# A change to a kernel

A Trainium2 kernel in raw Bass. Each change is traced through the code before it is run; then its result is given, and at the end why.

## The inputs

The reference program's inputs, by name, type and shape:

~~~text
x: float32 [16, 32, 128]
ctx_768: float32 [16, 512, 96]
L0_xattn_W_d2v: float32 [128, 96]
L0_xattn_b_d2v: float32 [128]
L0_xattn_W_img: float32 [128, 128]
L0_xattn_b_img: float32 [128]
L0_xattn_W_txt: float32 [128, 128]
L0_xattn_b_txt: float32 [128]
L0_xattn_W_att0: float32 [64, 128]
L0_xattn_b_att0: float32 [64]
L0_xattn_W_att1: float32 [64, 128]
L0_xattn_b_att1: float32 [64]
L0_xattn_W_f1: float32 [512, 256]
L0_xattn_b_f1: float32 [512]
L0_xattn_W_f2: float32 [128, 512]
L0_xattn_b_f2: float32 [128]
L0_attn_W_q: float32 [128, 128]
L0_attn_W_k: float32 [32, 128]
L0_attn_W_v: float32 [32, 128]
L0_attn_W_o: float32 [128, 128]
L0_ffn_gate_w1: float32 [128, 128]
L0_ffn_gate_b1: float32 [128]
L0_ffn_gate_w2: float32 [8, 128]
L0_ffn_gate_b2: float32 [8]
L0_ffn_W1: float32 [512, 128]
L0_ffn_b1: float32 [512]
L0_ffn_W2: float32 [128, 512]
L0_ffn_b2: float32 [128]
L0_ffn_TW1: float32 [8, 512, 128]
L0_ffn_Tb1: float32 [8, 512]
L0_ffn_TW2: float32 [8, 128, 512]
L0_ffn_Tb2: float32 [8, 128]
L1_xattn_Wq: float32 [128, 128]
L1_xattn_bq: float32 [128]
L1_xattn_Wk: float32 [96, 128]
L1_xattn_bk: float32 [128]
L1_xattn_Wv: float32 [96, 128]
L1_xattn_bv: float32 [128]
L1_xattn_Wo: float32 [128, 128]
L1_xattn_bo: float32 [128]
L1_attn_Wq: float32 [128, 128]
L1_attn_bq: float32 [128]
L1_attn_Wk: float32 [128, 128]
L1_attn_bk: float32 [128]
L1_attn_Wv: float32 [128, 128]
L1_attn_bv: float32 [128]
L1_attn_Wm: float32 [128, 128]
L1_attn_bm: float32 [128]
L1_ffn_w_freq_real: float32 [128, 128]
L1_ffn_w_freq_imag: float32 [128, 128]
L1_ffn_bias: float32 [128]
~~~

## The kernel

This version passes the check below. Parts that the changes do not touch are left out, as marked.

~~~python
import numpy as np
import concourse.bass as bass
from concourse import mybir
from contextlib import ExitStack
B, S, D = 16, 32, 128
P, DC = 512, 96
N = B * S
T = N // 128
CP = B * P
NCH = CP // 512
FF = 512
FC = FF // 128
E = 8
E1 = E + 1
H, HD = 16, 8
R = 4
LN_EPS = 1e-5
HEAD_SCALE = float(HD) ** -0.5
OFFSET = 1152.0
MAGIC = 1.5 * 2.0 ** 23 + 0x6400 + 128
ROUND = 1.5 * 2.0 ** 23
F16_TOP = 2048.0
MAX_FACTOR = 1024.0
MAX_FACTOR_PAIR = float(np.full(2, MAX_FACTOR, np.float16).view(np.float32)[0])
CLIP = 10000.0
X_COLS = {"d2v": (0, 128), "img": (128, 128), "txt": (256, 128), "att0": (384, 64),
          "att1": (448, 64), "f1": (512, 1024), "f2": (1536, 512)}
X_COUNT = [DC * D, D * D, D * D, D * 64, D * 64, 2 * D * FF, FF * D]
A_NAMES = ["q0", "k0", "v0", "o0", "gate1", "wo", "q1", "k1", "v1", "m1", "wr", "wi", "wk", "wv"]
A_COL = {n: 128 * i for i, n in enumerate(A_NAMES)}
A_WQR = 128 * len(A_NAMES)
A_G2 = A_WQR + 512
A_END = A_G2 + E
C_ID, C_COS, C_SIN = 0, 128, 192
C_HM, C_RM, C_MK0, C_MK1 = 256, 260, 264, 392
C_DC, C_DS, C_DCN, C_DSN, C_CNT = 520, 648, 776, 904, 1032
C_END = 1040
K_D2V, K_IMG, K_ATT, K_F1, K_G1, K_Z = 0, 1, 2, 3, 7, 8
K_BK, K_BV, K_BQR = 9, 10, 11
K_Q1, K_K1, K_V1 = 15, 16, 17
K_B1, K_TB1 = 18, 22
K_END = K_TB1 + FC * E
R_TXT, R_A0, R_A1, R_F2, R_BO, R_BM, R_FB, R_B2, R_G2 = (128 * i for i in range(9))
R_BQ = R_G2 + E
R_END = R_BQ + 128
Y_BANK = ((6, 7, 0), (1, 2, 3))
def perceiver(nc, x_in, ctx_in, wx_in, wa_in, w1_in, w2_in, const_in, cols_in, rows_in, out):
    f32, bf16, f16 = mybir.dt.float32, mybir.dt.bfloat16, mybir.dt.float16
    ALU, ACT, AX = mybir.AluOpType, mybir.ActivationFunctionType, mybir.AxisListType.X
    ctx = ExitStack()
    with ctx:
        def sb(name, shape, dt=f32):
            return ctx.enter_context(nc.sbuf_tensor(name, shape, dt))
        def sem(name):
            return ctx.enter_context(nc.semaphore(name))
        cx = sb("cx", [128, CP])
        yq = sb("yq", [128, CP])
        big = sb("big", [128, 2, CP])
        w1 = sb("w1", [128, E1 * FF])
        wa = sb("wa", [128, A_END])
        sa = sb("sa", [128, 2048 + B * R * 36])
        tern = sb("tern", [128, 2048], bf16)
        cst = sb("cst", [128, C_END])
        cols = sb("cols", [128, K_END])
        rows = sb("rows", [128, R_END])
        ones = sb("ones", [128, 128])
        identh = sb("identh", [128, 128], f16)
        mparts = sb("mparts", [128, 2, R, 3], f16)
# ... lines 69 to 82 left out
        mhalf = sb("mhalf", [128, T])
        sm = sb("sm", [128, 464])
        diag = sb("diag", [128, 128])
        avg = sb("avg", [128, B])
# ... lines 87 to 98 left out
        PS = ctx.enter_context(nc.psum_tensor("PS", [128, 8, 512], f32))
        kv_off = xT[:, 0:128]
        wx = sa[:, 0:2048]
        ft = mix[:, 256:512].rearrange("p (a b) -> p a b", a=2)
        kexp = sa[:, 0:2048].rearrange("p (h n) -> p h n", h=4)
# ... lines 104 to 117 left out
        khl = yq[:, :].bitcast(f16).rearrange("p (two n) -> p two n", two=2)
        kst = big[:, :, :].rearrange("p a n -> p (a n)").bitcast(f16).rearrange("p (r n) -> p r n", r=R)
        ident = cst[:, C_ID:C_ID + 128]
        hm = cst[:, C_HM:C_HM + 4]
        rm = cst[:, C_RM:C_RM + 4]
        M_V, M_G, M_SI, M_INV = 0, 20, 30, 40
        M_ABS, M_WS, M_TH, M_NTH = 50, 58, 66, 74
        M_SC = 82
        M_NMX, M_DEN, M_RD = 96, 104, 112
        M_Z4, M_RD64 = 124, 128
        M_AL, M_BE, M_ES, M_BKS, M_BQS, M_QB = 192, 193, 194, 195, 196, 200
        M_ABC = 204
        M_MX = 208
        M_HM = 224
        M_MAG, M_WA = 250, 251
        M_SAM = 256
        M_BND = 320
        M_LO, M_HI = M_BND + 6, M_BND + 7
        M_NAN = 336
        S_BANK, ST_BANK, M_BANK, O_BANK = (0, 1, 2), (3, 4), 7, (5, 6)
        def s1(i, n=1):
            return sm[:, i:i + n]
        KEYS_AFTER_ROUND = (((2, 2), (3, 3)), ((6, 2), (7, 3), (8, 4), (9, 5)))
        KEYS_IN_FF = ((10, 4), (11, 6), (12, 0), (13, 1), (14, 2), (15, 3))
        VALUES = (tuple((c, c % 4) for c in range(8)),
                  tuple((c, 4 + (c - 8) % 3) for c in range(8, 11)),
                  tuple((c, 5 + c % 2) for c in range(11, NCH)))
        LAG_T, LAG_O, ROWS_AT = 8, 13, 2
        VALUE_STEPS = [(b, r) for b in range(3) for r in range(1, R)][:len(VALUES[2])]
        P_BANK = (4, 6)
        MIX_BANK = (6, 7, 4, 5)
        def pt(i):
            return pt8[:, i % 12, :] if i % 12 < 8 else pt4[:, i % 12 - 8, :]
        def head_queries(r, h):
            return qe[0:96, r, :, 32 * h:32 * h + 32]
        def split_queries(r):
            return qs16[0:96, r, :].rearrange("p (b q) -> p b q", q=S)
        def col(i, n=1):
            return cols[:, i:i + n]
        def row(i, n=128):
            return rows[:, i:i + n]
        def A(name, p=128):
            return wa[0:p, A_COL[name]:A_COL[name] + 128]
        def TW(name):
            c, n = X_COLS[name]
            return tern[:, c:c + n]
        names = ["ld_x", "ld_ones", "ld_wx", "ld_wa", "ld_w1", "ld_w2", "ld_cst", "ld_cols", "ld_rows", "ld_tb2", "kst_done",
                 "out_done", "consts", "casts", "wabs", "ws_ps", "ln_veps", "ln_rstd", "ln_out", "gm_diag", "gm_ps",
                 "ternary", "txt_q", "txt_tp", "txt_qT", "txt_ps", "fk_tok", "fk_tp", "fkT",
                 "scale_ready", "f2_scale", "vp_ev", "ft_ok", "ctx_sums", "clip_step", "flag_ok", "nan_ok", "quant_dve", "quant_act", "quant_pool", "ctx_mm", "ctx_ev",
                 "kv_off_ps", "kv_mm", "kv_ev", "sc_ps", "sc_max", "sc_exp", "sc_tp", "sc_tev", "sc_teva", "pv_ps", "pv_read",
                 "f1_in", "f1_tp", "f1_qT", "f1_ps", "f1_ev", "f2_qd", "f2_qa", "f2_ps", "x_up", "x_tile", "x_done", "k_plain", "k_evp",
                 "xt_ps", "xt_ev", "xrep_ok", "qk_ps", "q_ev", "k_evd", "k_eva", "v_ps", "v_ev", "vones", "sa_ps", "sa_sub", "sa_exp",
                 "sa_tp", "sa_tevd", "sa_teva", "sa_pv", "sa_o", "ot_ps", "ot_ev", "wo_ps",
                 "g_ps", "g_relu", "g_x", "g_bc_ps", "z_ready", "u_ps", "u_pre", "u_act", "y_ps", "y_used",
                 "kp_ps", "kp_h", "kp_l", "vp_ps", "bound_in", "bound_ps", "scales_ok", "root_in", "root",
                 "lq_ps", "lq_ev", "lq_low", "lq_e", "lq_e2", "lq_e3", "key_ones", "ls_ps", "ls_max", "ls_parts", "split", "sum_step", "ls_rows_ps", "ls_rows", "lt_raw", "lt_clipped",
                 "lt_ps", "lt_exp", "lo_ps", "den_sum", "nan_marks", "nan_max",
                 "ft_ps", "lin_ps", "lin_ok", "fin_ps", "dve_link", "act_link", "pool_link"]
        s = {n: sem(n) for n in names}
        ld_ws = [sem(f"ld_ws{e}") for e in range(1, E1)]
        ld_ctx = [sem(f"ld_ctx{i}") for i in range(8)]
        block = ctx.enter_context(nc.Block())
        def chunk(c):
            return slice(512 * c, 512 * c + 512)
        def tile(t):
            return slice(128 * t, 128 * t + 128)
        @block.sync
        def _(sp):
            sp.dma_start(x[:, :, :], x_in.rearrange("(t p) d -> p t d", p=128)).then_inc(s["ld_x"], 16)
            sp.dma_start(cst[:, :], const_in).then_inc(s["ld_cst"], 16)
            sp.dma_start(wx, wx_in).then_inc(s["ld_wx"], 16)
            sp.dma_start(cols[:, :], cols_in).then_inc(s["ld_cols"], 16)
            w = CP // 8
            sp.dma_start(cx[DC:DC + 1, :], ctx_in[DC:DC + 1, :]).then_inc(s["ld_ones"], 16)
            for i in range(8):
                sp.dma_start(cx[0:DC, i * w:(i + 1) * w], ctx_in[0:DC, i * w:(i + 1) * w]).then_inc(ld_ctx[i], 16)
            sp.dma_start(rows[:, :], rows_in[:, 0:R_END]).then_inc(s["ld_rows"], 16)
            sp.dma_start(wa[:, :], wa_in).then_inc(s["ld_wa"], 16)
            sp.dma_start(w1[:, 0:FF], w1_in[:, 0:FF]).then_inc(s["ld_w1"], 16)
            sp.wait_ge(s["f2_ps"], 1)
            sp.dma_start(tb2, rows_in[:, R_END:R_END + E * D]).then_inc(s["ld_tb2"], 16)
            sp.wait_ge(s["pv_ps"], 2 * T)
            sp.wait_ge(s["kp_h"], NCH)
            sp.wait_ge(s["kp_l"], NCH)
            for r in range(R):
                for part in range(3):
                    sp.dma_start(kst[32 * part:32 * part + 32, r, :],
                                 khl[32 * r:32 * r + 32, part % 2, :]).then_inc(s["kst_done"], 16)
            sp.wait_ge(s["kst_done"], 3 * R * 16)
            sp.dma_start(w2, w2_in.rearrange("p (c e d) -> p c e d", c=FC, e=E1)).then_inc(s["ld_w2"], 16)
            sp.wait_ge(s["sa_pv"], 1)
            for e in range(1, E1):
                sp.dma_start(w1[:, e * FF:(e + 1) * FF], w1_in[:, e * FF:(e + 1) * FF]).then_inc(ld_ws[e - 1], 16)
            for t in range(T):
                sp.wait_ge(s["x_done"], t + 1)
                sp.dma_start(out[128 * t:128 * t + 128, :], x[:, t, :]).then_inc(s["out_done"], 16)
            sp.wait_ge(s["out_done"], 16 * T)
        @block.gpsimd
        def _(pool):
            links = [0]
            def link(ins):
                links[0] += 1
                ins.then_inc(s["pool_link"], 1)
                pool.wait_ge(s["pool_link"], links[0])
            def rstd_of(n):
                pool.wait_ge(s["ln_veps"], n + 1)
                pool.tensor_tensor(rstd[:, :], veps[:, :], mhalf[:, :], ALU.pow).then_inc(s["ln_rstd"], 1)
            pool.memset(mhalf[:, :], -0.5)
            link(pool.memset(sm[:, :], 0.0))
            pool.memset(s1(M_MAG), MAGIC)
            pool.memset(s1(M_QB + 2), 0.5)
            pool.memset(noff[:, :], -OFFSET)
            pool.memset(ones[:, :], 1.0).then_inc(s["consts"], 1)
            rstd_of(0)
            pool.wait_ge(s["ld_cst"], 16)
            pool.tensor_copy(identb[:, :], ident)
            pool.tensor_copy(identh[:, :], ident)
            pool.tensor_copy(maskb[:, :, :], cst[:, C_MK0:C_MK0 + 256].rearrange("p (a b) -> p a b", a=2))\
                .then_inc(s["casts"], 1)
            def quantise(layer, src, pn):
                pool.wait_ge(s["scale_ready"], layer + 1)
                for c in range(1, NCH, 4):
                    pool.tensor_scalar(yq[0:pn, chunk(c)], src[0:pn, chunk(c)], sm[0:pn, M_INV + layer:M_INV + layer + 1],
                                       MAGIC, ALU.mult, ALU.add).then_inc(s["quant_pool"], 1)
            def last_keys_head(k):
                pool.wait_ge(s["k_plain"], k + 1)
                pool.tensor_scalar(kexp[:, 3, :], mix[:, :], hm[:, 3:4], 1.0, ALU.mult, ALU.mult).then_inc(s["k_evp"], 1)
            def value_ones(k):
                for b in range(B):
                    last = pool.tensor_copy(vexp[:, b, :, 32:36], rm.unsqueeze(1).broadcast_to([128, R, 4]))
                last.then_inc(s["vones"], 1)
            quantise(0, cx, DC)
            quantise(1, big[:, 0, :], 128)
            quantise(2, big[:, 0, :], 128)
            pool.wait_ge(s["root_in"], 1)
            pool.tensor_tensor(s1(M_QB + 1), s1(M_QB), s1(M_QB + 2), ALU.pow).then_inc(s["root"], 1)
            value_ones(0)
            rstd_of(1)
            last_keys_head(0)
            pool.wait_ge(s["pv_ps"], 2 * T)
            pool.wait_ge(s["k_evp"], 1)
            link(pool.memset(big[96:99, 0, :], MAX_FACTOR_PAIR))
            rstd_of(2)
            pool.wait_ge(s["ln_rstd"], 3)
            pool.memset(big[96:99, 1, :], MAX_FACTOR_PAIR).then_inc(s["key_ones"], 1)
            pool.wait_ge(s["key_ones"], 1)
            pool.wait_ge(s["u_ps"], FC)
            value_ones(1)
            rstd_of(3)
            for r in range(R):
                pool.wait_ge(s["lq_low"], r + 1)
                pool.tensor_scalar(head_queries(r, 3), split_queries(r), hm[0:96, 3:4], 1.0, ALU.mult, ALU.mult)\
                    .then_inc(s["lq_e3"], 1)
            rstd_of(4)
            last_keys_head(1)
            rstd_of(5)
        @block.scalar
        def _(act):
            links = [0]
            def link(ins):
                links[0] += 1
                ins.then_inc(s["act_link"], 1)
                act.wait_ge(s["act_link"], links[0])
            def affine(o, i, scale=1.0, bias=0.0, func=ACT.Identity, **kw):
                return nc.scalar.activation(o, i, func, bias=bias, scale=scale, **kw)
            act.wait_ge(s["ld_wx"], 16)
            act.wait_ge(s["consts"], 1)
            for n, (c, w) in enumerate(X_COLS.values()):
                last = nc.scalar.activation(big[:, 0, c:c + w], wx[:, c:c + w], ACT.Abs, accum_out=s1(M_ABS + n))
            last.then_inc(s["wabs"], 1)
            def quantise(layer, src, pn):
                act.wait_ge(s["scale_ready"], layer + 1)
                for c in range(3, NCH, 4):
                    affine(yq[0:pn, chunk(c)], src[0:pn, chunk(c)], scale=sm[0:pn, M_INV + layer:M_INV + layer + 1],
                           bias=sm[0:pn, M_MAG:M_MAG + 1]).then_inc(s["quant_act"], 1)
            def ctx_evacuate(layer, bias, with_sum=False):
                for c in range(NCH):
                    act.wait_ge(s["ctx_mm"], NCH * layer + c + 1)
                    kw = {"accum_out": avg[:, c:c + 1]} if with_sum else {}
                    affine(big[:, 0, chunk(c)], PS[:, c % 4, :], scale=s1(M_SC + layer), bias=bias, **kw)\
                        .then_inc(s["ctx_ev"], 1)
            act.wait_ge(s["ld_ones"], 16)
            for b in range(B):
                act.wait_ge(ld_ctx[b // 2], 16)
                last = affine(big[0:DC + 1, 1, chunk(b)], cx[0:DC + 1, chunk(b)], accum_out=csum[0:DC + 1, b:b + 1])
            last.then_inc(s["ctx_sums"], 1)
            quantise(0, cx, DC)
            act.wait_ge(s["ld_cols"], 16)
            ctx_evacuate(0, col(K_D2V))
            act.wait_ge(s["ld_wa"], 16)
            nc.scalar.activation(mix[:, 0:128], A("wk"), ACT.Abs)
            nc.scalar.activation(mix[:, 128:256].rearrange("p (r n) -> p r n", r=R),
                                 wa[:, A_WQR:A_WQR + 512].rearrange("p (r n) -> p r n", r=R)[:, :, 0:32],
                                 ACT.Square).then_inc(s["bound_in"], 1)
            act.wait_ge(s["ft_ps"], 1)
            nc.scalar.copy(ft[:, 0, :], PS[:, 4, 0:128])
            affine(ft[:, 1, :], PS[:, 4, 128:256], scale=-1.0).then_inc(s["ft_ok"], 1)
            act.wait_ge(s["txt_tp"], 1)
            nc.scalar.copy(qT[:, :], PS[:, 6, 0:256].bitcast(bf16)).then_inc(s["txt_qT"], 1)
            quantise(1, big[:, 0, :], 128)
            ctx_evacuate(1, col(K_IMG), True)
            act.wait_ge(s["lin_ps"], 1)
            nc.scalar.copy(lin[:, :], PS[:, 6, 384:512]).then_inc(s["lin_ok"], 1)
            quantise(2, big[:, 0, :], 128)
            ctx_evacuate(2, col(K_ATT))
            def key_high(c, bank):
                act.wait_ge(s["kp_ps"], c + 1)
                affine(khl[:, 0, chunk(c)], PS[:, bank, :], scale=s1(M_AL)).then_inc(s["kp_h"], 1)
            act.wait_ge(s["scales_ok"], 1)
            for j in range(2):
                act.wait_ge(s["fk_tp"], j + 1)
                affine(xT[:, :], PS[:, 7, :], scale=float(D) ** -0.5).then_inc(s["fkT"], 1)
                for t in range(T):
# ... lines 332 to 334 left out
                    nc.scalar.activation(work[:, t, :], PS[:, t, :], ACT.Exp, bias=s1(M_NMX + t),
                                         accum_out=s1(M_DEN + t)).then_inc(s["sc_exp"], 1)
                for t in range(1, T, 2):
                    act.wait_ge(s["sc_tp"], T * j + t + 1)
# ... lines 339 to 353 left out
            for c, bank in KEYS_IN_FF[2:]:
                key_high(c, bank)
            def context_values(part, step=None):
                for c, bank in VALUES[part] if step is None else VALUES[part][step:step + 1]:
                    act.wait_ge(s["vp_ps"], c + 1)
                    nc.scalar.copy(cx[:, chunk(c)], PS[:, bank, :]).then_inc(s["vp_ev"], 1)
            context_values(0)
            def rows_to_features(n):
                act.wait_ge(s["xt_ps"], n)
                nc.scalar.copy(xT[:, :], PS[:, 7, :]).then_inc(s["xt_ev"], 1)
            def self_attention(k):
                act.wait_ge(s["qk_ps"], 2 * k + 1)
                affine(qTs[:, :], PS[:, 4, :], bias=col(K_Q1) if k else 0.0).then_inc(s["q_ev"], 1)
                act.wait_ge(s["k_plain"], k + 1)
                affine(kexp[:, 2, :], mix[:, :], scale=hm[:, 2:3]).then_inc(s["k_eva"], 1)
                def values(half):
                    act.wait_ge(s["v_ps"], 2 * k + half + 1)
                    b0 = 8 * (1 - half)
                    src = PS[:, 4 + b0 // 4:6 + b0 // 4, :].rearrange("p a (b r c) -> p (a b) r c", b=4, r=R)
                    for h in range(4):
                        affine(vexp[:, b0:b0 + 8, :, 8 * h:8 * h + 8], src[:, :, :, 8 * h:8 * h + 8],
                               scale=rm[:, h:h + 1]).then_inc(s["v_ev"], 1)
# ... lines 376 to 385 left out
                act.wait_ge(s["ot_ps"], k + 1)
                affine(xT[:, :], PS[:, 6, :], bias=col(K_V1) if k else 0.0).then_inc(s["ot_ev"], 1)
            rows_to_features(1)
            self_attention(0)
# ... lines 390 to 423 left out
        def _(dve):
            V = nc.vector
            links = [0]
            def link(ins):
                links[0] += 1
                ins.then_inc(s["dve_link"], 1)
                dve.wait_ge(s["dve_link"], links[0])
            def layer_norm(n, out_tile, done=None, product=None, stats=True):
                for t in range(T if stats else 0):
                    if product is not None:
                        ps_sem, k = product
                        dve.wait_ge(ps_sem, T * k + t + 1)
                        V.tensor_tensor(x[:, t, :], x[:, t, :], PS[:, t, 0:128], ALU.add).then_inc(s["x_tile"], 1)
                        n_tiles[0] += 1
                        if t:
                            dve.wait_ge(s["x_tile"], n_tiles[0] - 1)
                            V.bn_stats(bn[:, t - 1, :], x[:, t - 1, :])
                        if t == T - 1:
                            dve.wait_ge(s["x_tile"], n_tiles[0])
                            last = V.bn_stats(bn[:, t, :], x[:, t, :])
                    else:
                        last = V.bn_stats(bn[:, t, :], x[:, t, :])
                if stats:
                    link(last)
                for t in range(T):
                    last = V.bn_aggr(mv[:, t, :], bn[:, t, :])
                link(last)
                V.tensor_scalar(veps[:, :], mv[:, :, 1], LN_EPS, None, ALU.add).then_inc(s["ln_veps"], 1)
                dve.wait_ge(s["ln_rstd"], n + 1)
                for t in range(T):
                    last = V.tensor_scalar(out_tile[:, t, :], x[:, t, :], mv[:, t, 0:1], rstd[:, t:t + 1],
                                           ALU.subtract, ALU.mult)
                    if done is not None:
                        last.then_inc(done, 1)
                if done is None:
                    link(last)
            n_gmax, n_tiles = [0], [0]
            def maximum_of(i):
                n_gmax[0] += 1
                dve.wait_ge(s["gm_ps"], n_gmax[0])
                link(V.tensor_reduce(s1(M_G + i), PS[:, 7, 0:128], AX, ALU.max))
            def scales_of(i, ws):
                link(V.tensor_scalar(s1(M_SI + i), s1(M_G + i), 1e-8, 1.0 / 127.0, ALU.max, ALU.mult))
                V.tensor_tensor(s1(M_SC + i), s1(ws), s1(M_SI + i), ALU.mult)
                return V.reciprocal(s1(M_INV + i), s1(M_SI + i))
            def global_scale(i, ncols, ws, meanwhile=None):
                if ncols > 1:
                    link(V.tensor_reduce(s1(M_V + 18), s1(M_V, ncols), AX, ALU.max))
                v = s1(M_V + 18) if ncols > 1 else s1(M_V)
                V.tensor_scalar(diag[:, :], ident, v, None, ALU.mult).then_inc(s["gm_diag"], 1)
                if meanwhile is not None:
                    meanwhile()
                maximum_of(i)
                return scales_of(i, ws)
            dve.wait_ge(s["ld_x"], 16)
            dve.wait_ge(s["consts"], 1)
            layer_norm(0, xn)
            link(V.tensor_reduce(s1(M_V), xn[:, :, :].rearrange("p t d -> p (t d)"), AX, ALU.max,
                                 apply_absolute_value=True))
            dve.wait_ge(s["ld_cst"], 16)
            V.tensor_scalar(diag[:, :], ident, s1(M_V), None, ALU.mult).then_inc(s["gm_diag"], 1)
            def ctx_maxima(i0, i1):
                for i in range(i0, i1):
                    w = CP // 8
                    dve.wait_ge(ld_ctx[i], 16)
                    last = V.tensor_reduce(sm[0:DC, M_V + i:M_V + i + 1], cx[0:DC, i * w:(i + 1) * w], AX, ALU.max,
                                           apply_absolute_value=True)
                return last
            def ternary_of(which):
                for n, (c, w) in enumerate(X_COLS.values()):
                    if n in which:
                        last = V.tensor_scalar(tern[:, c:c + w], wx[:, c:c + w], s1(M_NTH + n), None, ALU.is_lt)
                link(last)
                for n, (c, w) in enumerate(X_COLS.values()):
                    if n in which:
                        V.scalar_tensor_tensor(tern[:, c:c + w], wx[:, c:c + w], s1(M_TH + n), tern[:, c:c + w],
                                               ALU.is_gt, ALU.subtract).then_inc(s["ternary"], 1)
            dve.wait_ge(s["gm_diag"], 1)
            link(V.memset(s1(M_V, 16), 0.0))
            ctx_maxima(0, 2)
            maximum_of(3)
            link(ctx_maxima(2, 8))
            def weight_scales():
                dve.wait_ge(s["ws_ps"], 1)
                link(V.tensor_tensor(s1(M_WS, 7), PS[:, 6, 0:7], cst[:, C_CNT:C_CNT + 7], ALU.mult))
                link(V.tensor_scalar(s1(M_WS, 7), s1(M_WS, 7), 1e-5, None, ALU.max))
                V.tensor_scalar(s1(M_TH, 7), s1(M_WS, 7), 0.5, None, ALU.mult)
                V.tensor_copy(sm[0:64, M_WA:M_WA + 1], sm[0:64, M_WS + 3:M_WS + 4])
                V.tensor_copy(sm[64:128, M_WA:M_WA + 1], sm[64:128, M_WS + 4:M_WS + 5])
                link(V.tensor_scalar(s1(M_NTH, 7), s1(M_WS, 7), -0.5, None, ALU.mult))
                ternary_of((0,))
            for layer in range(3):
                src, pn = (cx, DC) if layer == 0 else (big[:, 0, :], 128)
                if layer:
                    for c in range(NCH):
                        dve.wait_ge(s["ctx_ev"], NCH * (layer - 1) + c + 1)
                        last = V.tensor_reduce(s1(M_V + c), big[:, 0, chunk(c)], AX, ALU.max, apply_absolute_value=True)
                    link(last)
                last = global_scale(layer, 8 if layer == 0 else NCH, (M_WS, M_WS + 1, M_WA)[layer],
                                    weight_scales if layer == 0 else None)
                last.then_inc(s["scale_ready"], 1)
                dve.wait_ge(s["scale_ready"], layer + 1)
                for c in range(0, NCH, 2):
                    V.tensor_scalar(yq[0:pn, chunk(c)], src[0:pn, chunk(c)], sm[0:pn, M_INV + layer:M_INV + layer + 1],
                                    MAGIC, ALU.mult, ALU.add).then_inc(s["quant_dve"], 1)
                if layer == 0:
                    link(scales_of(3, M_WS + 2))
                    link(V.tensor_scalar(tmp[:, :, :], xn[:, :, :], s1(M_INV + 3), ROUND, ALU.mult, ALU.add))
                    V.tensor_scalar(qb[:, :, :], tmp[:, :, :], ROUND, None, ALU.subtract).then_inc(s["txt_q"], 1)
                    ternary_of((1, 2, 3, 4))
                elif layer == 1:
                    dve.wait_ge(s["kv_off_ps"], 1)
                    dve.wait_ge(s["ft_ok"], 1)
                    V.tensor_copy(kv_off, PS[:, 4, 256:384])
                    dve.wait_ge(s["txt_ps"], 1)
                    dve.wait_ge(s["ld_rows"], 16)
                    V.scalar_tensor_tensor(fused[:, :, :], PS[:, 5, :].rearrange("p (t d) -> p t d", t=T), s1(M_SC + 3),
                                           row(R_TXT).unsqueeze(1).broadcast_to([128, T, D]), ALU.mult, ALU.add)
            def bound_step(n):
                if n == 0:
                    V.tensor_reduce(s1(M_BND), PS[:, 6, 0:128], AX, ALU.max)
                    V.tensor_reduce(s1(M_BND + 1), PS[:, 6, 128:256], AX, ALU.max)
                    V.tensor_scalar(s1(M_BND + 3), s1(M_G), 1.0, None, ALU.max)
                    link(V.tensor_reduce(s1(M_BND + 2), row(R_BQ), AX, ALU.max, apply_absolute_value=True))
                elif n == 1:
                    V.tensor_tensor(s1(M_BND + 4), s1(M_BND), s1(M_BND + 3), ALU.mult)
                    V.tensor_scalar(s1(M_QB), s1(M_BND + 1), float(D), None, ALU.mult).then_inc(s["root_in"], 1)
                    V.tensor_scalar(meanv[:, :], PS[:, 6, 256:256 + B], 1.0 / P, None, ALU.mult)
                elif n == 2:
                    dve.wait_ge(s["root"], 1)
                    link(V.tensor_tensor(s1(M_BND + 5), s1(M_QB + 1), s1(M_BND + 2), ALU.add))
                    link(V.tensor_scalar(s1(M_BND + 4, 2), s1(M_BND + 4, 2), 1e-30, 1.0 / F16_TOP, ALU.max, ALU.mult))
                elif n == 3:
                    V.reciprocal(s1(M_AL, 2), s1(M_BND + 4, 2))
# ... lines 558 to 568 left out
            dve.wait_ge(s["lin_ok"], 1)
            dve.wait_ge(s["ld_cols"], 16)
            for c in range(NCH):
                dve.wait_ge(s["kv_mm"], c + 1)
                V.tensor_tensor(big[:, 1, chunk(c)].rearrange("p (k n) -> p k n", k=4),
                                PS[:, 4 + c % 2, :].rearrange("p (k n) -> p k n", k=4),
                                kv_off.unsqueeze(1).broadcast_to([128, 4, 128]), ALU.add).then_inc(s["kv_ev"], 1)
                if c % 2:
                    bound_step(c // 2)
            def key_low(c, bank):
                dve.wait_ge(s["kp_h"], c + 1)
                V.scalar_tensor_tensor(khl[:, 1, chunk(c)], PS[:, bank, :], s1(M_AL), khl[:, 0, chunk(c)],
                                       ALU.mult, ALU.subtract).then_inc(s["kp_l"], 1)
            for j in range(2):
                if j:
                    V.memset(tmp[:, :, 0:64], 0.0)
                else:
                    V.memset(tmp[:, :, 64:128], 0.0)
                V.tensor_tensor(tmp[:, :, 64 * j:64 * j + 64], fused[:, :, 0:64], fused[:, :, 64:128], ALU.add)\
# ... lines 588 to 591 left out
                for t in range(T):
                    dve.wait_ge(s["sc_ps"], T * j + t + 1)
                    V.tensor_reduce(s1(M_NMX + t), PS[:, t, :], AX, ALU.max, negate=True).then_inc(s["sc_max"], 1)
                dve.wait_ge(s["fk_tok"], j + 1)
                V.scalar_tensor_tensor(fused[:, :, :], row(R_A0 + 128 * j).unsqueeze(1).broadcast_to([128, T, D]), 0.1,
# ... lines 597 to 625 left out
            link(last)
            global_scale(6, FC, M_WS + 6).then_inc(s["f2_scale"], 1)
            dve.wait_ge(s["f2_scale"], 1)
            for fc in (0, 2):
# ... lines 630 to 680 left out
            def add_bias(r):
                link(V.tensor_tensor(x[:, :, :], x[:, :, :], row(r).unsqueeze(1).broadcast_to([128, T, D]), ALU.add))
# ... lines 683 to 707 left out
            add_bias(R_B2)
            dve.wait_ge(s["ld_tb2"], 16)
            for e in range(E):
                for t in range(T):
# ... lines 712 to 747 left out
            def clip(i):
                sc = PS[:, S_BANK[i % 3], :]
                V.tensor_copy(mix[:, :], sc).then_inc(s["clip_step"], 1)
                dve.wait_ge(s["clip_step"], 3 * i + 1)
                V.tensor_tensor(mix[:, :], mix[:, :], mix[:, :], ALU.not_equal).then_inc(s["clip_step"], 1)
                dve.wait_ge(s["clip_step"], 3 * i + 2)
                V.tensor_reduce(s1(M_NAN + 64 + i), mix[:, :], AX, ALU.max)
                V.tensor_scalar(sc, sc, s1(M_LO), s1(M_HI), ALU.max, ALU.min).then_inc(s["clip_step"], 1)
                dve.wait_ge(s["clip_step"], 3 * i + 3)
            def clip_transposed(i):
                dve.wait_ge(s["lt_raw"], i + 1)
                sc = PS[:, ST_BANK[i % 2], :]
                V.tensor_scalar(sc, sc, s1(M_LO), s1(M_HI), ALU.max, ALU.min).then_inc(s["lt_clipped"], 1)
            def split_maximum(b, n):
                k = b % 2
# ... lines 763 to 791 left out
            def sum_denominators(g):
                dve.wait_ge(s["lo_ps"], 2 * g + 2)
                V.tensor_reduce(s1(M_NAN + g), PS[:, O_BANK[g % 2], 256:512], AX, ALU.add).then_inc(s["den_sum"], 1)
# ... lines 795 to 827 left out
            dve.wait_ge(s["nan_marks"], 1)
            V.tensor_reduce(s1(M_V), s1(M_NAN, 128), AX, ALU.max).then_inc(s["nan_max"], 1)
            sum_heads(g, 2)
            dve.wait_ge(s["nan_max"], 1)
            V.tensor_scalar(diag[:, :], ident, s1(M_V), None, ALU.mult).then_inc(s["gm_diag"], 1)
            sum_heads(g, 3)
            sum_heads(g, 4)
            dve.wait_ge(s["gm_ps"], n_gmax[0] + 1)
            V.tensor_reduce(s1(M_V + 1), PS[:, 7, 0:128], AX, ALU.max).then_inc(s["nan_max"], 1)
            sum_heads(g, 5)
            dve.wait_ge(s["nan_max"], 2)
# ... lines 839 to 856 left out
        def _(pe):
            def mm(o, lhsT, rhs, start=True, stop=True, **kw):
                return nc.tensor.matmul(o, lhsT, rhs, start=start, stop=stop, **kw)
            n_gmax = [0]
            def spread_max():
                n_gmax[0] += 1
                pe.wait_ge(s["gm_diag"], n_gmax[0])
                mm(PS[:, 7, 0:128], ones[:, :], diag[:, :]).then_inc(s["gm_ps"], 1)
            def transpose_rows(bank, src, idm, f=None):
                for t in range(T):
                    o = PS[:, bank, tile(t)] if f is None else PS[:, bank, 0:256].bitcast(bf16)[:, tile(t)]
                    last = nc.tensor.transpose(o, src[:, t, :], idm)
                return last
            pe.wait_ge(s["consts"], 1)
            spread_max()
            pe.wait_ge(s["wabs"], 1)
            mm(PS[:, 6, 0:7], ones[:, :], s1(M_ABS, 7)).then_inc(s["ws_ps"], 1)
            def quantised(layer, c):
                if c % 2 == 0:
                    pe.wait_ge(s["quant_dve"], 8 * layer + c // 2 + 1)
                elif c % 4 == 1:
                    pe.wait_ge(s["quant_pool"], 4 * layer + c // 4 + 1)
                else:
                    pe.wait_ge(s["quant_act"], 4 * layer + c // 4 + 1)
            cosm, sinm = cst[:, C_DC:C_DC + 128], cst[:, C_DS:C_DS + 128]
            cosn, nsinn = cst[:, C_DCN:C_DCN + 128], cst[:, C_DSN:C_DSN + 128]
            att = tern[:, 384:512]
            noff4 = noff[:, :].unsqueeze(1).broadcast_to([128, 4, 128])
            for layer in range(3):
                w = (TW("d2v")[0:DC, :], TW("img"), att)[layer]
                pn = DC if layer == 0 else 128
                if layer == 1:
                    pe.wait_ge(s["ld_wa"], 16)
                    mm(PS[:, 4, 0:128], A("wr"), cosm, stop=False)
                    mm(PS[:, 4, 0:128], A("wi"), sinm, start=False)
                    mm(PS[:, 4, 128:256], A("wi"), cosn, stop=False)
                    mm(PS[:, 4, 128:256], A("wr"), nsinn, start=False).then_inc(s["ft_ps"], 1)
                    pe.wait_ge(s["casts"], 1)
                    pe.wait_ge(s["txt_q"], 1)
                    transpose_rows(6, qb, identb[:, :], 1).then_inc(s["txt_tp"], 1)
                spread_max()
                if layer == 1:
                    pe.wait_ge(s["txt_qT"], 1)
                    for t in range(T):
                        last = mm(PS[:, 5, tile(t)], qT[:, tile(t)], TW("txt"))
                    last.then_inc(s["txt_ps"], 1)
                    mm(PS[:, 4, 256:384], noff[:, :], att).then_inc(s["kv_off_ps"], 1)
                    pe.wait_ge(s["bound_in"], 1)
                    pe.wait_ge(s["ctx_sums"], 1)
                    mm(PS[:, 6, 0:128], ones[:, :], mix[:, 0:128])
                    mm(PS[:, 6, 128:256], ones[:, :], mix[:, 128:256])
                    mm(PS[:, 6, 256:256 + B], A("wv", DC + 1), csum[0:DC + 1, :]).then_inc(s["bound_ps"], 1)
                if layer == 2:
                    pe.wait_ge(s["ft_ok"], 1)
                    mm(PS[:, 6, 384:512], ft[:, 0, :], cosn, stop=False)
                    mm(PS[:, 6, 384:512], ft[:, 1, :], sinm, start=False).then_inc(s["lin_ps"], 1)
                pe.wait_ge(s["ternary"], 5 if layer else 1)
                for c in range(NCH):
                    quantised(layer, c)
                    if NCH * layer + c >= 4:
                        pe.wait_ge(s["ctx_ev"], NCH * layer + c - 3)
                    mm(PS[:, c % 4, :], w, y16[0:pn, chunk(c)], stop=False)
                    mm(PS[:, c % 4, :], w, noff4[0:pn], start=False).then_inc(s["ctx_mm"], 1)
                    if layer == 2:
                        if c >= 2:
# ... lines 922 to 926 left out
            def keys(c, bank):
                mm(PS[:, bank, :], wk, cx[0:DC + 1, chunk(c)]).then_inc(s["kp_ps"], 1)
            for j in range(2):
                pe.wait_ge(s["fk_tok"], j + 1)
                transpose_rows(7, tmp, ident).then_inc(s["fk_tp"], 1)
                pe.wait_ge(s["fkT"], j + 1)
                pe.wait_ge(s["ctx_ev"], 3 * NCH)
                pe.wait_ge(s["kv_ev"], NCH)
                for t in range(T):
                    if j:
                        pe.wait_ge(s["kp_l"], t + 1)
                    for b in range(4):
                        c = 128 * t + 32 * b
                        last = mm(PS[32 * b:32 * b + 32, t, :], xT[:, c:c + 32], big[:, 0, chunk(4 * t + b)])
                    last.then_inc(s["sc_ps"], 1)
                def transposed(t):
                    pe.wait_ge(s["sc_exp"], T * j + t + 1)
                    if t >= 2:
                        if t % 2:
                            pe.wait_ge(s["sc_teva"], 2 * j + 1)
                        else:
                            pe.wait_ge(s["sc_tev"], 2 * j + 1)
                    for k in range(4):
                        last = nc.tensor.transpose(PS[:, 4 + t % 2, tile(k)], work[:, t, tile(k)], ident)
                    last.then_inc(s["sc_tp"], 1)
                def mixed(t):
                    if t % 2:
                        pe.wait_ge(s["sc_teva"], 2 * j + t // 2 + 1)
                    else:
                        pe.wait_ge(s["sc_tev"], 2 * j + t // 2 + 1)
                    for k in range(4):
                        for b in range(4):
                            c = 512 * (4 * t + b) + 128 * k + 64 * j
                            last = mm(PS[32 * b:32 * b + 32, MIX_BANK[t], 0:128],
                                      wt[:, t, 128 * k + 32 * b:128 * k + 32 * b + 32],
                                      big[:, 1, c:c + 64].unsqueeze(1).broadcast_to([128, 2, 64]),
                                      start=(k == 0), stop=(k == 3))
                    last.then_inc(s["pv_ps"], 1)
# ... lines 965 to 985 left out
            for fc in range(FC):
                pe.wait_ge(s["kp_l"], 6 if fc < 2 else 5 + fc)
                mm(PS[:, fc, :], TW("f1")[:, 128 * fc:128 * fc + 128], qT[:, :], stop=False)
                mm(PS[:, fc, :], TW("f1")[:, FF + 128 * fc:FF + 128 * fc + 128], avg_rows, start=False)\
# ... lines 990 to 1005 left out
            last.then_inc(s["f2_ps"], 1)
            def context_values(part, step=None):
                for n, (c, bank) in enumerate(VALUES[part] if step is None else VALUES[part][step:step + 1]):
                    n += step or 0
                    if part == 0 and c < 4:
                        pe.wait_ge(s["kp_l"], 13 + c)
                    elif n >= (4, 3, 2)[part]:
                        pe.wait_ge(s["vp_ev"], c - (3, 2, 1)[part])
                    for k in range(4):
                        a = 512 * c + 128 * k
                        last = mm(PS[:, bank, tile(k)], cx[0:DC + 1, a:a + 128], wv)
                    last.then_inc(s["vp_ps"], 1)
            context_values(0)
            def rows_to_features(n, src):
                for t in range(T):
                    pe.wait_ge(s["ln_out"], T * (n - 1) + t + 1)
                    last = nc.tensor.transpose(PS[:, 7, tile(t)], src[:, t, :], ident)
                last.then_inc(s["xt_ps"], 1)
            def self_attention(k):
# ... lines 1025 to 1027 left out
                mm(PS[:, 5, :], A(kk), xT[:, :]).then_inc(s["qk_ps"], 1)
                def values(half):
                    for b in range(8 * (1 - half), 8 * (2 - half)):
                        last = mm(PS[:, 4 + b // 4, tile(b % 4)],
                                  xrep[:, tile(b)], A(v))
                    last.then_inc(s["v_ps"], 1)
# ... lines 1034 to 1071 left out
                pe.wait_ge(s["sa_o"], k + 1)
                transpose_rows(6, tmp, ident).then_inc(s["ot_ps"], 1)
                pe.wait_ge(s["ot_ev"], k + 1)
                for t in range(T):
# ... lines 1076 to 1082 left out
            def hidden(fc, e):
                return mm(PS[:, 2 + fc, :], w1[:, FF * e + 128 * fc:FF * e + 128 * fc + 128],
                          zz[:, e - 1, :] if e else xT[:, :], start=(e == 0), stop=(e == E))
            pe.wait_ge(s["ld_w1"], 16)
            pe.wait_ge(s["vp_ev"], len(VALUES[0]) + len(VALUES[1]))
            hidden(0, 0)
            hidden(1, 0)
            pe.wait_ge(s["g_x"], 1)
            mm(PS[:, 1, 0:128], ones[:, :], mix[:, 0:128]).then_inc(s["g_bc_ps"], 1)
            hidden(2, 0)
            hidden(3, 0)
            for fc in range(FC):
# ... lines 1095 to 1099 left out
                last.then_inc(s["u_ps"], 1)
            pe.wait_ge(s["ld_w2"], 16)
            for t in range(T):
                if t >= 2:
# ... lines 1104 to 1117 left out
            def scores(i):
                b, r = i // R, i % R
                if i >= 3:
                    pe.wait_ge(s["ls_max"], i - 2)
                if b == 0:
                    pe.wait_ge(s["lq_ev"], r + 1)
                    pe.wait_ge(s["lq_e"], 2 * r + 2)
                    pe.wait_ge(s["lq_e2"], r + 1)
                    pe.wait_ge(s["lq_e3"], r + 1)
                mm(PS[:, S_BANK[i % 3], :], qe[0:96, r, b, :], kst[0:96, r, chunk(b)]).then_inc(s["ls_ps"], 1)
            def maxima_rows(b):
                pe.wait_ge(s["ls_parts"], b + 1)
                if b >= 1:
                    pe.wait_ge(s["ls_rows"], b)
                for r in range(R):
                    last = mm(PS[96:99, M_BANK, tile(r)], mparts[:, b % 2, r, :], identh[:, :])
                last.then_inc(s["ls_rows_ps"], 1)
# ... lines 1135 to 1139 left out
                def products(p0, p1, start):
                    for k in range(4):
                        last = mm(PS[:, ST_BANK[i % 2], tile(k)], kst[p0:p1, r, 512 * b + 128 * k:512 * b + 128 * k + 128],
                                  qe[p0:p1, r, b, :], start=start and k == 0, skip_group_check=True)
                    return last
# ... lines 1145 to 1150 left out
            def outputs(b, k):
# ... lines 1152 to 1168 left out
                if k == 3:
                    last.then_inc(s["lo_ps"], 1)
            pe.wait_ge(s["kst_done"], 3 * R * 16)
            pe.wait_ge(s["key_ones"], 1)
            for n in range(R * B + LAG_O):
# ... lines 1174 to 1212 left out
def _pad(a, rows=128):
    z = np.zeros((rows, a.shape[1]), np.float32)
    z[:a.shape[0]] = a
    return z
def kernel(**inputs):
# ... lines 1218 to 1223 left out
    def rep_heads(w):
        return np.repeat(w.reshape(R, 1, HD, D), 4, axis=1).reshape(D, D).T
    wx = np.concatenate([_pad(v[X + "W_d2v"].T), v[X + "W_img"].T, v[X + "W_txt"].T, v[X + "W_att0"].T,
                         v[X + "W_att1"].T, v[X + "W_f1"].T[:128], v[X + "W_f1"].T[128:]]
                        + [v[X + "W_f2"].T[128 * c:128 * c + 128] for c in range(FC)], axis=1)
    wqr = np.tile(v[X1 + "Wq"].reshape(D, R, 1, 32), (1, 1, 4, 1)).reshape(D, 512)
# ... lines 1230 to 1240 left out
    cols = np.concatenate([c1(v[X + "b_d2v"]), c1(v[X + "b_img"]),
                           c1(np.concatenate([v[X + "b_att0"], v[X + "b_att1"]])), c1(v[X + "b_f1"]),
                           c1(v[F0 + "gate_b1"]), np.zeros((128, 3), np.float32),
                           c1(np.tile(v[X1 + "bq"].reshape(R, 1, 32), (1, 4, 1)).reshape(512)),
# ... lines 1245 to 1250 left out
    arrays = {
        "x_in": v["x"].reshape(N, D), "ctx_in": np.concatenate([v["ctx_768"].reshape(CP, DC).T, np.ones((1, CP), np.float32)]), "wx_in": wx, "wa_in": wa,
        "w1_in": w1, "w2_in": w2, "const_in": _constants(), "cols_in": cols, "rows_in": np.tile(row[None], (128, 1)),
# ... lines 1254 to 1256 left out
    args = [nc.dram_tensor(k, a.shape, _mybir.dt.float32, kind="ExternalInput").ap() for k, a in arrays.items()]
    args.append(nc.dram_tensor("out", (N, D), _mybir.dt.float32, kind="ExternalOutput").ap())
# ... lines 1259 to 1261 left out
~~~

## The check

Each version is built for the chip and then run in the instruction-level simulator with its race detector on. The run must end, and the outputs must be finite and agree with the reference within bounds. A version can fail by a data race, a semaphore race, a deadlock, NaN or inf, wrong values, a read of memory that it has not written, or a refusal by the build. The simulator fills memory that was never written with NaN and refuses most reads of bytes that still belong to an earlier tile.

## Change 1, to the kernel above

~~~diff
--- before.py
+++ after.py
@@ -25,6 +25,7 @@
 CLIP = 10000.0
 X_COLS = {"d2v": (0, 128), "img": (128, 128), "txt": (256, 128), "att0": (384, 64),
           "att1": (448, 64), "f1": (512, 1024), "f2": (1536, 512)}
+X_FF = 512
 X_COUNT = [DC * D, D * D, D * D, D * 64, D * 64, 2 * D * FF, FF * D]
 A_NAMES = ["q0", "k0", "v0", "o0", "gate1", "wo", "q1", "k1", "v1", "m1", "wr", "wi", "wk", "wv"]
 A_COL = {n: 128 * i for i, n in enumerate(A_NAMES)}
@@ -161,7 +162,7 @@
         def TW(name):
             c, n = X_COLS[name]
             return tern[:, c:c + n]
-        names = ["ld_x", "ld_ones", "ld_wx", "ld_wa", "ld_w1", "ld_w2", "ld_cst", "ld_cols", "ld_rows", "ld_tb2", "kst_done",
+        names = ["ld_x", "ld_id", "ld_cnt", "ld_wf", "wabs_f", "ws_f_ps", "ld_ones", "ld_wx", "ld_wa", "ld_w1", "ld_w2", "ld_cst", "ld_cols", "ld_rows", "ld_tb2", "kst_done",
                  "out_done", "consts", "casts", "wabs", "ws_ps", "ln_veps", "ln_rstd", "ln_out", "gm_diag", "gm_ps",
                  "ternary", "txt_q", "txt_tp", "txt_qT", "txt_ps", "fk_tok", "fk_tp", "fkT",
                  "scale_ready", "f2_scale", "vp_ev", "ft_ok", "ctx_sums", "clip_step", "flag_ok", "nan_ok", "quant_dve", "quant_act", "quant_pool", "ctx_mm", "ctx_ev",
@@ -185,13 +186,16 @@
         @block.sync
         def _(sp):
             sp.dma_start(x[:, :, :], x_in.rearrange("(t p) d -> p t d", p=128)).then_inc(s["ld_x"], 16)
-            sp.dma_start(cst[:, :], const_in).then_inc(s["ld_cst"], 16)
-            sp.dma_start(wx, wx_in).then_inc(s["ld_wx"], 16)
-            sp.dma_start(cols[:, :], cols_in).then_inc(s["ld_cols"], 16)
+            sp.dma_start(ident, const_in[:, C_ID:C_ID + 128]).then_inc(s["ld_id"], 16)
+            sp.dma_start(cst[:, C_CNT:C_END], const_in[:, C_CNT:C_END]).then_inc(s["ld_cnt"], 16)
+            sp.dma_start(wx[:, 0:X_FF], wx_in[:, 0:X_FF]).then_inc(s["ld_wx"], 16)
             w = CP // 8
             sp.dma_start(cx[DC:DC + 1, :], ctx_in[DC:DC + 1, :]).then_inc(s["ld_ones"], 16)
             for i in range(8):
                 sp.dma_start(cx[0:DC, i * w:(i + 1) * w], ctx_in[0:DC, i * w:(i + 1) * w]).then_inc(ld_ctx[i], 16)
+            sp.dma_start(cols[:, :], cols_in).then_inc(s["ld_cols"], 16)
+            sp.dma_start(wx[:, X_FF:2048], wx_in[:, X_FF:2048]).then_inc(s["ld_wf"], 16)
+            sp.dma_start(cst[:, 128:C_CNT], const_in[:, 128:C_CNT]).then_inc(s["ld_cst"], 16)
             sp.dma_start(rows[:, :], rows_in[:, 0:R_END]).then_inc(s["ld_rows"], 16)
             sp.dma_start(wa[:, :], wa_in).then_inc(s["ld_wa"], 16)
             sp.dma_start(w1[:, 0:FF], w1_in[:, 0:FF]).then_inc(s["ld_w1"], 16)
@@ -283,9 +287,12 @@
                 return nc.scalar.activation(o, i, func, bias=bias, scale=scale, **kw)
             act.wait_ge(s["ld_wx"], 16)
             act.wait_ge(s["consts"], 1)
-            for n, (c, w) in enumerate(X_COLS.values()):
-                last = nc.scalar.activation(big[:, 0, c:c + w], wx[:, c:c + w], ACT.Abs, accum_out=s1(M_ABS + n))
-            last.then_inc(s["wabs"], 1)
+            def weight_sums(n0, n1):
+                for n, (c, w) in list(enumerate(X_COLS.values()))[n0:n1]:
+                    last = nc.scalar.activation(big[:, int(n0 > 0), c:c + w], wx[:, c:c + w], ACT.Abs,
+                                                 accum_out=s1(M_ABS + n))
+                last.then_inc(s["wabs"], 1)
+            weight_sums(0, 5)
             def quantise(layer, src, pn):
                 act.wait_ge(s["scale_ready"], layer + 1)
                 for c in range(3, NCH, 4):
@@ -305,6 +312,9 @@
             quantise(0, cx, DC)
             act.wait_ge(s["ld_cols"], 16)
             ctx_evacuate(0, col(K_D2V))
+            act.wait_ge(s["ld_wf"], 16)
+            act.wait_ge(s["ctx_sums"], 1)
+            weight_sums(5, 7)
             act.wait_ge(s["ld_wa"], 16)
             nc.scalar.activation(mix[:, 0:128], A("wk"), ACT.Abs)
             nc.scalar.activation(mix[:, 128:256].rearrange("p (r n) -> p r n", r=R),
@@ -480,7 +490,7 @@
             layer_norm(0, xn)
             link(V.tensor_reduce(s1(M_V), xn[:, :, :].rearrange("p t d -> p (t d)"), AX, ALU.max,
                                  apply_absolute_value=True))
-            dve.wait_ge(s["ld_cst"], 16)
+            dve.wait_ge(s["ld_id"], 16)
             V.tensor_scalar(diag[:, :], ident, s1(M_V), None, ALU.mult).then_inc(s["gm_diag"], 1)
             def ctx_maxima(i0, i1):
                 for i in range(i0, i1):
@@ -503,14 +513,20 @@
             ctx_maxima(0, 2)
             maximum_of(3)
             link(ctx_maxima(2, 8))
-            def weight_scales():
-                dve.wait_ge(s["ws_ps"], 1)
-                link(V.tensor_tensor(s1(M_WS, 7), PS[:, 6, 0:7], cst[:, C_CNT:C_CNT + 7], ALU.mult))
-                link(V.tensor_scalar(s1(M_WS, 7), s1(M_WS, 7), 1e-5, None, ALU.max))
-                V.tensor_scalar(s1(M_TH, 7), s1(M_WS, 7), 0.5, None, ALU.mult)
-                V.tensor_copy(sm[0:64, M_WA:M_WA + 1], sm[0:64, M_WS + 3:M_WS + 4])
-                V.tensor_copy(sm[64:128, M_WA:M_WA + 1], sm[64:128, M_WS + 4:M_WS + 5])
-                link(V.tensor_scalar(s1(M_NTH, 7), s1(M_WS, 7), -0.5, None, ALU.mult))
+            def weight_scales(part):
+                n0, n = ((0, 5), (5, 2))[part]
+                dve.wait_ge(s["ws_ps"], part + 1)
+                link(V.tensor_tensor(s1(M_WS + n0, n), PS[:, 6, 280 * part:280 * part + n], cst[:, C_CNT + n0:C_CNT + n0 + n],
+                                     ALU.mult))
+                link(V.tensor_scalar(s1(M_WS + n0, n), s1(M_WS + n0, n), 1e-5, None, ALU.max))
+                V.tensor_scalar(s1(M_TH + n0, n), s1(M_WS + n0, n), 0.5, None, ALU.mult)
+                if part == 0:
+                    V.tensor_copy(sm[0:64, M_WA:M_WA + 1], sm[0:64, M_WS + 3:M_WS + 4])
+                    V.tensor_copy(sm[64:128, M_WA:M_WA + 1], sm[64:128, M_WS + 4:M_WS + 5])
+                link(V.tensor_scalar(s1(M_NTH + n0, n), s1(M_WS + n0, n), -0.5, None, ALU.mult))
+            def weights_of_layer_0():
+                dve.wait_ge(s["ld_cnt"], 16)
+                weight_scales(0)
                 ternary_of((0,))
             for layer in range(3):
                 src, pn = (cx, DC) if layer == 0 else (big[:, 0, :], 128)
@@ -520,18 +536,20 @@
                         last = V.tensor_reduce(s1(M_V + c), big[:, 0, chunk(c)], AX, ALU.max, apply_absolute_value=True)
                     link(last)
                 last = global_scale(layer, 8 if layer == 0 else NCH, (M_WS, M_WS + 1, M_WA)[layer],
-                                    weight_scales if layer == 0 else None)
+                                    weights_of_layer_0 if layer == 0 else None)
                 last.then_inc(s["scale_ready"], 1)
                 dve.wait_ge(s["scale_ready"], layer + 1)
                 for c in range(0, NCH, 2):
                     V.tensor_scalar(yq[0:pn, chunk(c)], src[0:pn, chunk(c)], sm[0:pn, M_INV + layer:M_INV + layer + 1],
                                     MAGIC, ALU.mult, ALU.add).then_inc(s["quant_dve"], 1)
                 if layer == 0:
+                    dve.wait_ge(s["ld_cst"], 16)
                     link(scales_of(3, M_WS + 2))
                     link(V.tensor_scalar(tmp[:, :, :], xn[:, :, :], s1(M_INV + 3), ROUND, ALU.mult, ALU.add))
                     V.tensor_scalar(qb[:, :, :], tmp[:, :, :], ROUND, None, ALU.subtract).then_inc(s["txt_q"], 1)
                     ternary_of((1, 2, 3, 4))
                 elif layer == 1:
+                    weight_scales(1)
                     dve.wait_ge(s["kv_off_ps"], 1)
                     dve.wait_ge(s["ft_ok"], 1)
                     V.tensor_copy(kv_off, PS[:, 4, 256:384])
@@ -870,7 +888,7 @@
             pe.wait_ge(s["consts"], 1)
             spread_max()
             pe.wait_ge(s["wabs"], 1)
-            mm(PS[:, 6, 0:7], ones[:, :], s1(M_ABS, 7)).then_inc(s["ws_ps"], 1)
+            mm(PS[:, 6, 0:5], ones[:, :], s1(M_ABS, 5)).then_inc(s["ws_ps"], 1)
             def quantised(layer, c):
                 if c % 2 == 0:
                     pe.wait_ge(s["quant_dve"], 8 * layer + c // 2 + 1)
@@ -887,6 +905,7 @@
                 pn = DC if layer == 0 else 128
                 if layer == 1:
                     pe.wait_ge(s["ld_wa"], 16)
+                    pe.wait_ge(s["ld_cst"], 16)
                     mm(PS[:, 4, 0:128], A("wr"), cosm, stop=False)
                     mm(PS[:, 4, 0:128], A("wi"), sinm, start=False)
                     mm(PS[:, 4, 128:256], A("wi"), cosn, stop=False)
@@ -903,6 +922,8 @@
                     mm(PS[:, 4, 256:384], noff[:, :], att).then_inc(s["kv_off_ps"], 1)
                     pe.wait_ge(s["bound_in"], 1)
                     pe.wait_ge(s["ctx_sums"], 1)
+                    pe.wait_ge(s["wabs"], 2)
+                    mm(PS[:, 6, 280:282], ones[:, :], s1(M_ABS + 5, 2)).then_inc(s["ws_ps"], 1)
                     mm(PS[:, 6, 0:128], ones[:, :], mix[:, 0:128])
                     mm(PS[:, 6, 128:256], ones[:, :], mix[:, 128:256])
                     mm(PS[:, 6, 256:256 + B], A("wv", DC + 1), csum[0:DC + 1, :]).then_inc(s["bound_ps"], 1)
~~~

### Trace

1. Hunks in order.
- `X_FF = 512` is added.
- Semaphores `ld_id`, `ld_cnt`, `ld_wf`, `wabs_f`, `ws_f_ps` are added; the last two have no printed use.
- SP: the single `cst` load becomes three: `ident` (columns 0:128, `ld_id`), 1032:1040 (`ld_cnt`) and 128:1032 (`ld_cst`). `wx` becomes 0:512 (`ld_wx`) and 512:2048 (`ld_wf`). `cols` moves after the context.
- ACT: `weight_sums(0, 5)` writes `big[:, 0, 0:512]`; `weight_sums(5, 7)` writes `big[:, 1, 512:2048]` after `ctx_evacuate(0)`. `wabs` now reaches 2.
- DVE: waits `ld_id` before `diag`, `ld_cnt` in layer 0, `ld_cst` after the layer 0 quantisation. `weight_scales(part)` reads PS bank 6 at 0:5 or 280:282; part 1 runs in layer 1.
- PE: the first sum matmul is 5 columns wide, `ld_cst` is awaited in layer 1, and a new matmul into `PS[:, 6, 280:282]` increments `ws_ps` just before the three bound matmuls.

2. Coverage of `cst`. 0:128, 128:1032 and 1032:1040 tile 0:C_END, with `C_CNT` = 1032 and `C_END` = 1040. No column is left unwritten. `wx` is covered by 0:512 and 512:2048, and `f1` starts at 512, `f2` at 1536, so entries 0 to 4 (end 512) need only `ld_wx`. The sizes agree.

3. Who reads `ident`, and behind which semaphore? DVE: `dve.wait_ge(s["ld_id"], 16)` precedes the first `diag`, so all later DVE reads are covered. PE reaches its `ident` transposes only after `gm_diag`, incremented by DVE after `ld_id`. Pool is different:
`pool.wait_ge(s["ld_cst"], 16)`
`pool.tensor_copy(identb[:, :], ident)`
`pool.tensor_copy(identh[:, :], ident)`.
In the old code `ld_cst` covered columns 0:128. Now it is the semaphore of columns 128:1032 only.

4. Does Pool learn of `ld_id` some other way? Its earlier wait is `ln_veps` >= 1 in `rstd_of(0)`. DVE increments `ln_veps` inside `layer_norm(0, xn)`, which stands before `dve.wait_ge(s["ld_id"], 16)`. The links are Pool's own. SP does not wait between its loads. So no semaphore chain leads from the `ident` DMA to the two Pool copies.

5. Could the shared SP queue supply the order? The Trainium skill's DMA page states that completion is not FIFO per issuing engine. It also states that the increment is a strongly ordered write that lands after every earlier write of the same SDMA engine. Both loads span 128 partitions, so each uses k = 16, and on silicon a full `ld_cst` would in effect follow the `ident` bytes. That is an argument about engine counts, not a semaphore on those bytes. The page's rule for authors is to wait on the completion of the DMA whose data is read. The finding stands as a doubt on `cst[:, 0:128]`, with some chance that the simulator models the ring and lets it through.

6. `ld_cnt`: `weights_of_layer_0` waits on it before `weight_scales(0)`; part 1 reads 1037:1039 later on the same engine. Closed. The PE reads of `cosm`, `sinm` follow `pe.wait_ge(s["ld_cst"], 16)`. Closed too.

7. Do the ACT scratch writes collide? `big[:, 0, 0:512]` is written before `wabs` = 1; `ctx_evacuate(0)` follows `ctx_mm`, and PE waits `wabs` >= 1 earlier. The second group writes `big[:, 1, 512:2048]` where the context sums wrote partitions 0:97; `act.wait_ge(s["ctx_sums"], 1)` orders that. DVE's `kv_ev` writes to `big[:, 1]` follow `kv_mm` of layer 2, after PE's `wabs` >= 2. All ordered.

8. Is `wx[:, 512:2048]` ready for DVE's ternary of entries 5 and 6? That call lies in omitted lines. `weight_scales(1)` waits `ws_ps` >= 2, which comes from PE after `wabs` >= 2, which comes from ACT after `ld_wf`. Anything after layer 1 on DVE is covered; thresholds `M_TH + 5` and 6 are written there as well.

9. Can the new waits cycle? In layer 1 PE's `spread_max` precedes the wait for `wabs` 2; ACT's second sums need only `ld_wf` and `ctx_sums`. DVE issues its layer 1 quantisation before waiting for `ws_ps` 2. PE's layer 1 context matmuls come after the increment. ACT reaches `txt_qT` after `ft_ps`, which PE raises earlier. No cycle appears, and `ws_ps` counts 1 then 2 with a single producer.

10. Bank 6 in layer 1. PE issues:
`mm(PS[:, 6, 280:282], ...).then_inc(s["ws_ps"], 1)`, then `mm(PS[:, 6, 0:128], ...)`, `mm(PS[:, 6, 128:256], ...)`, `mm(PS[:, 6, 256:256 + B], ...)`.
Columns are disjoint: 256 + 16 = 272, below 280. Each is a complete group, so clearing written-bits loses no open sum. DVE meanwhile waits `ws_ps` >= 2 and reads `PS[:, 6, 280:282]`.

11. Does anything keep the DVE read away from the three later writes? PE has no wait between them, and DVE waits for the first matmul only; `bound_ps` is not awaited by `weight_scales(1)`. The Trainium skill's PSUM page says that a TensorE write and a VectorE read in one bank and quadrant at once collide even at disjoint columns. All four matmuls and the read span all 128 partitions.

12. Timing of that pair: DVE first quantises eight 512-column chunks after `scale_ready`, so PE may well be done by then. PE also waits for ACT's second sums and `bound_in`, so the gap is not guaranteed. The pair is unordered whatever the timing. Compare the older uses: bank 4's `kv_off` write follows `txt_qT`, which ACT raises after reading bank 4, and the bound reads follow `lin_ok`. The printed order there keeps engines apart; the new read has no such line.

13. Later bank 6 writes: `lin_ps` in layer 2 follows `spread_max`, which needs `gm_diag` issued by DVE after `weight_scales(1)`. That direction is ordered.

14. Legality: matmul widths 5 and 2, fp32 operands and one PSUM input in each DVE instruction raise nothing. No buffers grow.

15. Weighing. Values, waits counts and coverage are right. One ordering is missing on every schedule, the DVE read of bank 6 against PE's bound matmuls, met in layer 1; Pool's copies of `ident` without `ld_id`, met early in the run, remain a doubt. The bank 6 pair is a data race; the `ident` copies, if they are unordered, touch the same bytes. The forecast is a data race, reported first on `cst[:, 0:128]`. The doubt is whether the simulator credits queue order and tolerates the unsynchronised bank.

Verdict before the run: it fails with a data race (chance of passing: 24 in 100).

### Result

The version failed with a data race.

~~~text
PsumBankConflict: PSUM bank conflict (core 0): DVE READ(PS) and the earlier PE WRITE(PS) both use PSUM bank 6, partitions 0-31, and nothing orders them: the earlier instruction is PE instruction #53 and engine DVE is only synchronized with PE instructions through #50.
Prior Instruction I-3193 :  PE Matmult out=[dt.float32@PS_set+3328:[[4096, 128], [1, 16]]] in=[dt.float32@csum_set:[[16, 97], [1, 16]], dt.float32@wa_set+1664:[[2312, 97], [1, 128]]] start_tensor_calc=True stop_tensor_calc=True tile_size=(128, 128) tile_position=(0, 0)  update:S[bound_ps]++1
Current Instruction I-936 : DVE TensorTensor wait:S[ws_ps]>=2 out=[dt.float32@sm_set+63:[[464, 128], [1, 2]]] in=[dt.float32@PS_set+3352:[[4096, 128], [1, 2]], dt.float32@cst_set+1037:[[1040, 128], [1, 2]]] op=AluOpType.mult  update:S[dve_link]++1
~~~

## Trying a fix

Step 11: PE #53, `csum` at 3328 = 6·512 + 256, against DVE's read at 3352 = 6·512 + 280; `ws_ps` >= 2 reaches only #50. Issuing the sum last covers #51 to #53 without another wait. A `ld_id` wait on Pool, for the doubt of step 3, is added too.

~~~diff
--- before.py
+++ after.py
@@ -235,4 +235,5 @@
             pool.memset(ones[:, :], 1.0).then_inc(s["consts"], 1)
             rstd_of(0)
+            pool.wait_ge(s["ld_id"], 16)
             pool.wait_ge(s["ld_cst"], 16)
             pool.tensor_copy(identb[:, :], ident)
@@ -924,8 +925,8 @@
                     pe.wait_ge(s["ctx_sums"], 1)
                     pe.wait_ge(s["wabs"], 2)
-                    mm(PS[:, 6, 280:282], ones[:, :], s1(M_ABS + 5, 2)).then_inc(s["ws_ps"], 1)
                     mm(PS[:, 6, 0:128], ones[:, :], mix[:, 0:128])
                     mm(PS[:, 6, 128:256], ones[:, :], mix[:, 128:256])
                     mm(PS[:, 6, 256:256 + B], A("wv", DC + 1), csum[0:DC + 1, :]).then_inc(s["bound_ps"], 1)
+                    mm(PS[:, 6, 280:282], ones[:, :], s1(M_ABS + 5, 2)).then_inc(s["ws_ps"], 1)
                 if layer == 2:
                     pe.wait_ge(s["ft_ok"], 1)
~~~

`ws_ps` = 2 now follows all four bank 6 matmuls of layer 1. The next printed write there, for `lin_ps`, follows `gm_diag`, which DVE raises after its read. Counts stay 1 and 2, columns stay disjoint, and neither the moved matmul nor Pool's wait on an independent load closes a cycle. The remaining risk is a later fault in left-out lines, likely around the ternary of entries 5 and 6; passing is the likelier outcome. Chance of passing: 86 in 100.

The patched version passed the check.

The pass confirms that raising `ws_ps` from the last of the four matmuls orders the bank 6 read; the patched version was not run on a chip. The patch cures the fault and keeps the split loads and the split sums. DVE's read now waits for the three bound matmuls, which it must not overlap in any case. A DVE wait for `bound_ps` >= 1 before `weight_scales(1)` was another place. No run tested Pool's `ld_id` wait alone.

## Why change 1 failed

The Trainium skill's PSUM page says that a TensorE write and a VectorE read in one bank and quadrant must be kept apart, and that matmuls start and complete in program order. Before the change the one sums matmul was followed in bank 6 by the transposes, which wait for `txt_q`; DVE raises that after its read. Change 1 added a second sums matmul with three more bank 6 matmuls behind it; DVE waited for the first of the four only, and PE did not wait for DVE's read.

On a chip an actual overlap raises `PSUM_COLLISION` and can return wrong data. Whether these instructions overlap there is not run; nothing prevents it.

The trace in hindsight. The forecast of a data race was right. Steps 10 to 12 decided it. Step 15's "reported first on `cst[:, 0:128]`" is false: the report names bank 6. Steps 3 to 5 remain a doubt: the patched version adds Pool's `ld_id` wait together with the moved matmul, so its pass does not show whether the checker would object to the `ident` copies without that wait, and it settles nothing about a chip. In the failed run those copies came before the reported read, because PE waits for `casts` before it raises `ws_ps` to 2, and the one report shown does not name them. Step 8 leans partly on left-out lines.

To carry over. When a matmul that releases another engine's PSUM read is inserted before other matmuls into the same bank, check that the semaphore awaited is raised by the last of them, or that the later ones wait for the read. Disjoint columns do not remove the need; disjoint quadrants do.
